# A change to a kernel

A Trainium2 kernel in raw Bass. Each change is traced through the code before it is run; then its result is given, and at the end why.

## The inputs

From the reference program:

~~~python
kernel_name = 'mk_xattn_seq_d4_seqx_r8_858b66'
~~~

The reference program's inputs, by name, type and shape:

~~~text
x: float32 [1, 1024, 128]
ctx_1024: float32 [1, 6404, 128]
mask_1x1xSxS_bk0: bool [1, 1, 1024, 1024]
L0_xattn_attn_norm_w: float32 [128]
L0_xattn_to_qkv_w: float32 [128, 3072]
L0_xattn_to_out_w: float32 [1024, 128]
L0_xattn_persist_mem: float32 [16, 16, 64]
L0_xattn_mem_pool_norm_w: float32 [128]
L0_xattn_to_mem_tokens_w: float32 [128, 128]
L0_xattn_ff_norm_w: float32 [128]
L0_xattn_ff_w1: float32 [128, 682]
L0_xattn_ff_b1: float32 [682]
L0_xattn_ff_w2: float32 [341, 128]
L0_xattn_ff_b2: float32 [128]
L1_xattn_Wq: float32 [128, 128]
L1_xattn_bq: float32 [128]
L1_xattn_Wk: float32 [128, 128]
L1_xattn_bk: float32 [128]
L1_xattn_Wv: float32 [128, 128]
L1_xattn_bv: float32 [128]
L1_xattn_Wo: float32 [128, 128]
L1_xattn_bo: float32 [128]
L1_xattn_W1: float32 [128, 512]
L1_xattn_b1: float32 [512]
L1_xattn_W2: float32 [512, 128]
L1_xattn_b2: float32 [128]
L2_xattn_Wq: float32 [128, 128]
L2_xattn_Wk: float32 [128, 128]
L2_xattn_Wv: float32 [128, 128]
L2_xattn_Wo: float32 [128, 128]
L2_xattn_bo: float32 [128]
L2_xattn_ln_gamma: float32 [128]
L2_xattn_ln_beta: float32 [128]
L3_xattn_sa_wq: float32 [128, 128]
L3_xattn_sa_bq: float32 [128]
L3_xattn_sa_wk: float32 [128, 128]
L3_xattn_sa_bk: float32 [128]
L3_xattn_sa_wv: float32 [128, 128]
L3_xattn_sa_bv: float32 [128]
L3_xattn_sa_wo: float32 [128, 128]
L3_xattn_sa_bo: float32 [128]
L3_xattn_ca_wq: float32 [128, 128]
L3_xattn_ca_bq: float32 [128]
L3_xattn_ca_wk: float32 [128, 128]
L3_xattn_ca_bk: float32 [128]
L3_xattn_ca_wv: float32 [128, 128]
L3_xattn_ca_bv: float32 [128]
L3_xattn_ca_wo: float32 [128, 128]
L3_xattn_ca_bo: float32 [128]
L3_xattn_ff_w1: float32 [128, 512]
L3_xattn_ff_b1: float32 [512]
L3_xattn_ff_w2: float32 [512, 128]
L3_xattn_ff_b2: float32 [128]
L3_xattn_ln1_g: float32 [128]
L3_xattn_ln1_b: float32 [128]
L3_xattn_ln2_g: float32 [128]
L3_xattn_ln2_b: float32 [128]
L3_xattn_ln3_g: float32 [128]
L3_xattn_ln3_b: float32 [128]
~~~

## The kernel

This version passes the check below. Parts that the changes do not touch are left out, as marked.

~~~python
# ... lines 1 to 3 stand in the diff
from concourse import mybir
F32 = mybir.dt.float32
BF16 = mybir.dt.bfloat16
U8 = mybir.dt.uint8
ACT = mybir.ActivationFunctionType
ALU = mybir.AluOpType
AX = mybir.AxisListType
P = 128
N = 1024
C = 128
H = 16
HD = C // H
M = 6404
TPI = 4
NPART = 3
NTILE = -(-M // P)
LAST_KEYS = M - (NTILE - 1) * P
CHUNK = 512
NCHUNK = -(-M // CHUNK)
K_RUNS = (3, 2, 1)
NTERM = sum(K_RUNS)
RUN_ROW = [1 + HD * sum(K_RUNS[:p]) for p in range(NPART)]
NR = 1 + NTERM * HD
VC = 3 * HD + 1
QT = N // P
HALF = 512
KRING = 3
KEY_DMAS = 16 * NPART
WV = HD + 1
KROWS = NTERM * HD
# ... lines 34 to 47 stand in the diff
PAIR_OF_ONES = float(np.uint32(0x3F803F80).view(np.float32))
SCALE = 1.0 / np.sqrt(np.float32(HD))
DH = 64
SEG = 64
NEX = 32
WK = SEG + NEX
NPAIR = H // 2
NSEG = N // SEG
# ... lines 56 to 69 left out
class Core:
    def __init__(self, nc, ctx):
        self.nc = nc
        self.ctx = ctx
        self.count = 0
# ... lines 75 to 82 left out
        self.rest_rows = [ctx.enter_context(nc.semaphore(f"rest_rows_{n}")) for n in range(3)]
        self.first_keys = [ctx.enter_context(nc.semaphore(f"first_keys_{n}")) for n in range(3)]
    def name(self, text):
        self.count += 1
        return f"{text}_{self.count}"
def scope_tools(k, ctx):
    nc = k.nc
    def sb(text, shape, dt=F32):
        return ctx.enter_context(nc.sbuf_tensor(k.name(text), shape, dt))
    def ps(text, shape):
        return ctx.enter_context(nc.psum_tensor(k.name(text), shape, F32))
    def sem(text):
        k.phase_sems.append(ctx.enter_context(nc.semaphore(k.name(text))))
        return k.phase_sems[-1]
# ... lines 97 to 107 left out
def linear(k, pieces, evacuate, on="vector", beside=None, beside_vector=None):
    nc = k.nc
    with ExitStack() as ctx:
        sb, ps, sem = scope_tools(k, ctx)
# ... lines 112 to 117 left out
        def _(pe):
            for n, (rows, cols, pairs) in enumerate(pieces):
                if n >= 4:
                    pe.wait_ge(bank_free, base + n - 3)
                for i, (w, a) in enumerate(pairs):
                    mm = pe.matmul(banks[n % 4][0:rows, 0:cols], w, a, start=(i == 0), stop=(i == len(pairs) - 1))
                mm.then_inc(product_ready, 1)
        def take(eng):
            for n, (rows, cols, _) in enumerate(pieces):
                eng.wait_ge(product_ready, base + n + 1)
                evacuate(eng, n, banks[n % 4][0:rows, 0:cols]).then_inc(bank_free, 1)
        if beside_vector is not None:
# ... lines 130 to 132 left out
        if beside is not None:
# ... lines 134 to 144 left out
def steps(k, on, fns):
    nc = k.nc
    with ExitStack() as ctx:
        _, _, sem = scope_tools(k, ctx)
# ... lines 149 to 152 left out
        def chain(eng):
            for n, f in enumerate(fns):
# ... lines 155 to 169 left out
def rms_norm(k, x, w, out, squares, root, n=N):
# ... lines 171 to 173 left out
    with ExitStack() as ctx:
        _, ps, sem = scope_tools(k, ctx)
        bank = [ps("mean", [P, HALF]) for _ in parts]
# ... lines 177 to 182 left out
        def _(pe):
            for c in parts:
                pe.wait_ge(squared, c + 1)
                pe.matmul(bank[c][:, 0:width], k.mean_w[:], cols(squares, c, width), start=True, stop=True)\
# ... lines 187 to 206 left out
        sb, ps, sem = scope_tools(k, ctx)
# ... lines 208 to 243 left out
def layer_norm(k, x, g, b, out, centred, root, beside=None):
    nc = k.nc
    with ExitStack() as ctx:
        sb, ps, sem = scope_tools(k, ctx)
        bank = [ps("mean", [P, HALF]) for _ in range(2)]
# ... lines 249 to 267 left out
        def _(pe):
            for c in range(2):
                pe.matmul(bank[c][:], k.mean_w[:], cols(x, c), start=True, stop=True).then_inc(mean_ready, 1)
# ... lines 271 to 288 left out
        def _(dve):
            for c in range(2):
                dve.wait_ge(mean_ready, c + 1)
                dve.tensor_tensor(cols(centred, c), cols(x, c), bank[c][:], ALU.subtract).then_inc(centred_ready, 1)
# ... lines 293 to 297 left out
            for c in range(2):
                dve.wait_ge(inverse_ready, c + 1)
                dve.wait_ge(squared, c + 1)
                dve.tensor_tensor(cols(centred, c), cols(centred, c), spread[c][:], ALU.mult).then_inc(scaled, 1)
def narrow_means(k, pe, power, squares, c):
    for t in range(4):
        mm = pe.matmul(power[c][:, t:t + 1], cols(squares, 4 * c + t, P), k.mean_w[:, 0:1], start=True, stop=True)
# ... lines 305 to 312 left out
    sb, _, _ = scope_tools(k, k.ctx)
# ... lines 314 to 326 left out
        _, _, sem = scope_tools(k, ctx)
        loaded = [sem("loaded") for _ in range(3)]
        constant = sem("constant")
# ... lines 330 to 346 left out
        for name, _, _ in named:
# ... lines 348 to 361 left out
    sb, _, _ = scope_tools(k, k.ctx)
# ... lines 363 to 365 left out
        sb, _, _ = scope_tools(k, lctx)
# ... lines 367 to 375 left out
def ring_keys(k, rows, h, base, lo=0, hi=M):
    at = ((h + base) % KRING) * M
    return k.key_ring[rows, at + lo:at + hi]
def load_keys(k, sp, h, base, k_parts, loaded):
    for half in range(2):
# ... lines 381 to 394 left out
        sb, _, _ = scope_tools(k, lctx)
# ... lines 396 to 437 left out
def project_values_and_keys(k, xn, wv, vs, wk, bk, k_parts, beside_vector):
    nc = k.nc
    with ExitStack() as ctx:
        sb, ps, sem = scope_tools(k, ctx)
        bank = [ps("v_product", [P, HALF]) for _ in range(4)]
# ... lines 443 to 455 left out
        def _(pe):
# ... lines 457 to 463 left out
            def keys(c):
                if c >= 4:
                    pe.wait_ge(rest_ready, c - 3)
                pe.matmul(kbank[c % 4][:, 0:chunk_width(c)], wk, k.ctx_t[:, CHUNK * c:CHUNK * c + chunk_width(c)],
                          start=True, stop=True).then_inc(k_product, 1)
# ... lines 469 to 473 left out
        def _(act):
# ... lines 475 to 478 left out
            for g in range(NSEG):
# ... lines 480 to 486 left out
                act.activation(vs[:, g, :], bank[g % 4][:], ACT.Copy).then_inc(copied, 1)
# ... lines 488 to 490 left out
        def _(dve):
# ... lines 492 to 496 left out
            for c in range(NCHUNK):
# ... lines 498 to 501 left out
                dve.scalar_tensor_tensor(out=rest[:, c % 3, 0:w], in0=kbank[c % 4][:, 0:w], scalar=bk,
                                         in1=part[:, 0, c % 3, 0:w], op0=ALU.add, op1=ALU.subtract).then_inc(rest_ready, 1)
# ... lines 504 to 508 left out
        def _(sp):
# ... lines 510 to 514 left out
            for b in range(3):
                sp.wait_ge(stored[b], 16 * NPART * len(range(b, NCHUNK, 3)))
def project_extra_values(k, mem_tok, wv, vx):
    nc = k.nc
    with ExitStack() as ctx:
        _, ps, sem = scope_tools(k, ctx)
        bank = ps("v_extra_product", [P, HALF])
# ... lines 522 to 530 left out
        def _(dve):
            dve.wait_ge(projected, 1)
            for half in range(2):
                rows = slice(DH * half + NEX, DH * (half + 1))
                dve.tensor_tensor(vx[rows, :], bank[rows, :], vx[rows, :], ALU.add)
def project_rotary(k, w_qkv, w_swap, xn, cos, sin, qp, kp):
    nc = k.nc
    jobs = [(kind, p, c) for p in range(H // 2) for kind in range(2) for c in range(2)]
    with ExitStack() as ctx:
        sb, ps, sem = scope_tools(k, ctx)
# ... lines 541 to 558 left out
        def _(dve):
            for n, (kind, p, c) in enumerate(jobs):
# ... lines 561 to 563 left out
                dve.tensor_tensor(by_cos[:, n % 2, :], plain[n % 2][:], cols(cos, c), ALU.mult).then_inc(turned, 1)
                dve.tensor_tensor(by_sin[:, n % 2, :], swapped[n % 2][:], cols(sin, c), ALU.mult).then_inc(turned, 1)
        @block.gpsimd
        def _(pool):
            for n, (kind, p, c) in enumerate(jobs):
# ... lines 569 to 573 left out
                pool.tensor_tensor(out, parts[0], parts[1], ALU.add).then_inc(summed, 1)
def windowed_attention(k, qp, kp, kx, vs, vx, mask):
    nc = k.nc
    with ExitStack() as ctx:
        sb, ps, sem = scope_tools(k, ctx)
# ... lines 579 to 582 left out
        pr = sb("probs", [P, 2, 2, QT, WK])
# ... lines 584 to 589 left out
        scores_ready = sem("scores_ready")
        masked_ready = sem("masked_ready")
        max_ready = sem("max_ready")
        exp_ready = sem("exp_ready")
# ... lines 594 to 614 left out
        def _(pe):
            def scores(p, c):
# ... lines 617 to 627 left out
                if c == 1:
                    mm.then_inc(scores_ready, 1)
            def turn(p, c):
# ... lines 631 to 639 left out
            def values(p, c):
# ... lines 641 to 644 left out
                for t in range(4):
                    for par in range(2):
                        for x in range(2):
                            at = P * t + SEG * par
# ... lines 649 to 653 left out
                for par in range(2):
                    for x in range(2):
                        rows = extra(x)
# ... lines 657 to 674 left out
        def _(dve):
            m3 = mask[:].unsqueeze(1).to_broadcast([P, QT, WK])
            def mask_and_maximum(p):
                dve.wait_ge(scores_ready, p + 1)
# ... lines 679 to 681 left out
                for x in range(2):
                    dve.scalar_tensor_tensor(out=pr[:, p % 2, x, :, :], in0=score[x][:, :, 0:WK], scalar=float(DH) ** -0.5,
                                             in1=m3, op0=ALU.mult, op1=ALU.add).then_inc(masked_ready, 1)
# ... lines 685 to 688 left out
            def normalise_pair(p):
                for x in range(2):
                    dve.wait_ge(exp_ready, QT * (2 * p + x + 1))
# ... lines 692 to 722 left out
        def _(act):
            def exps(p, x):
# ... lines 725 to 727 left out
                for t in range(QT):
                    act.activation(pr[:, p % 2, x, t, :], pr[:, p % 2, x, t, :], ACT.Exp, bias=nmax[:, p % 2, x, t:t + 1],
                                   accum_out=tot[:, p % 2, x, t:t + 1]).then_inc(exp_ready, 1)
# ... lines 731 to 746 left out
def project_windowed(k, w_o, o_pairs, k_parts, ones_row):
    nc = k.nc
    with ExitStack() as ctx:
        _, ps, sem = scope_tools(k, ctx)
        bank = [ps("o_product", [P, HALF]) for _ in range(2)]
# ... lines 752 to 768 left out
        def _(pe):
            for h in range(H):
                for par in range(2):
                    rows = slice(SEG * par, SEG * (par + 1))
# ... lines 773 to 785 left out
        sb, _, _ = scope_tools(k, lctx)
# ... lines 787 to 809 left out
def query_terms(k, src, w, bias, q_rows, rows_of, rest_fetched, whole=False):
    nc = k.nc
    with ExitStack() as ctx:
        sb, ps, sem = scope_tools(k, ctx)
        bank = [ps("q_product", [P, HALF]) for _ in range(2)]
# ... lines 815 to 827 left out
        def _(pe):
            for c in range(2):
                pe.matmul(bank[c][:], w, cols(src, c), start=True, stop=True).then_inc(projected, 1)
# ... lines 831 to 842 left out
        def _(dve):
            for c in range(2):
                dve.wait_ge(projected, c + 1)
                if bias is None:
                    dve.tensor_scalar(cols(qf, c), bank[c][:], float(SCALE), None, ALU.mult).then_inc(scaled, 1)
# ... lines 848 to 885 left out
        sb, ps, sem = scope_tools(k, ctx)
# ... lines 887 to 1011 left out
def self_attention(k, tk, ni, kb, qb, vb, k_parts, o_raw, mask, mask_bytes, any_key, next_k_parts):
# ... lines 1013 to 1015 left out
    with ExitStack() as ctx:
        sb, ps, sem = scope_tools(k, ctx)
# ... lines 1018 to 1021 left out
        pr = sb("probs", [P, 2 * TPI, HALF])
        pr_low = sb("probs_low", [P, 2 * TPI, HALF], BF16)
        mx = sb("chunk_max", [P, 2 * ni * QT])
        nmax = sb("neg_max", [P, QT], BF16)
        keys_loaded = sem("keys_loaded")
        scores_ready = sem("scores_ready")
        exp_ready = sem("exp_ready")
# ... lines 1029 to 1032 left out
        max_taken = sem("max_taken")
# ... lines 1034 to 1060 left out
        def _(sp):
            def load(h, at):
                for p, run_length in enumerate(K_RUNS):
                    rows = RUN_ROW[p]
# ... lines 1065 to 1072 left out
            with sp.Fori(KRING, H) as h:
                at = sp.snap((h % KRING) * nk)
                scored = sp.snap((h - KRING + 1) * (2 * TPI * ni))
                sp.wait_ge(scores_ready, scored)
# ... lines 1077 to 1079 left out
        def _(pe):
            def max_chunk(h, i, n0, units):
                kof = pe.snap((h % KRING) * nk + i * cw)
                qof = pe.snap(h * N)
                for u in units:
                    n = n0 + u
                    if not (isinstance(n, int) and n < 2):
                        pe.wait_ge(max_taken, n - 1)
# ... lines 1088 to 1117 left out
            def body(h, i, first, last, ahead):
# ... lines 1119 to 1123 left out
                for j in range(TPI):
                    for c in range(2):
                        n = 2 * TPI * g + 2 * j + c
                        if not (isinstance(n, int) and n < 2):
                            pe.wait_ge(exp_ready, n - 1)
# ... lines 1129 to 1133 left out
                        mm.then_inc(scores_ready, 1)
                    if ahead and not (last and ends(h)):
                        if last:
# ... lines 1137 to 1141 left out
                    if j >= LAG:
                        if first and j == LAG and not (isinstance(h, int) and h == 0):
                            pe.wait_ge(acc_taken, h)
                        values(TPI * g + j - LAG, j - LAG, first_tile=first and j == LAG)
                    elif not (first and isinstance(h, int) and h == 0):
                        values(TPI * g + j - LAG, TPI + j - LAG, last_tile=first and j == LAG - 1)
                    if last and ahead and j in (1, 2):
# ... lines 1149 to 1161 left out
        def _(act):
            def max_into_queries(h, part):
                act.wait_ge(max_turned, 2 * h + part + 1)
                act.activation(qb[0:1, bass.ds(h * N + part * HALF, HALF)], small[0:1, :], ACT.Copy)\
                   .then_inc(max_in_q, 1)
            def body(h, i, first, last, ahead):
                g = h * ni + i
                g = g if isinstance(g, int) else act.snap(g)
                for j in range(TPI):
                    tile = TPI * g + j
                    for c in range(2):
                        act.wait_ge(scores_ready, 2 * TPI * g + 2 * j + c + 1)
                        if c == 0 and not (isinstance(tile, int) and tile < TPI):
                            act.wait_ge(tile_used, tile - TPI + 1)
                        act.activation(pr[0:tk, 2 * j + c, :], sc_bank[c][0:tk, :], ACT.Exp).then_inc(exp_ready, 1)
                    if last and ahead and j in (1, 2):
# ... lines 1178 to 1182 left out
        def _(pool):
            def body(h, i, first, last, ahead):
# ... lines 1185 to 1187 left out
                for j in range(TPI):
                    pool.wait_ge(exp_ready, 2 * TPI * g + 2 * j + 1)
                    pool.tensor_tensor(pr_low[0:tk, 2 * j, 0:mine], pr[0:tk, 2 * j, 0:mine], high(2 * j, 0, mine),
# ... lines 1191 to 1193 left out
        def _(dve):
            def take_max(n, slot, i, u):
                dve.wait_ge(max_scores, n + 1)
                dve.tensor_reduce(mx[:, bass.ds(slot * (ni * QT) + i * QT + 2 * u, 2)], mx_bank[u % 2][:, :, 0:cw],
                                  AX.X, ALU.max).then_inc(max_taken, 1)
            def head_maximum(h, taken):
                dve.wait_ge(max_taken, taken)
# ... lines 1201 to 1203 left out
                dve.tensor_reduce(nmax[:], mx[:, bass.ds(slot * (ni * QT), ni * QT)].rearrange("p (i t) -> p t i", t=QT),
# ... lines 1205 to 1209 left out
            def low_part(tiles_before, slot, of_last_head=False):
                dve.wait_ge(exp_ready, 2 * tiles_before + 2)
                if of_last_head:
                    half, a = 2 * slot, HALF // 2
                    dve.tensor_tensor(pr_low[0:tk, half, a:HALF], pr[0:tk, half, a:HALF], high(half, a, HALF),
                                      ALU.subtract)
                half = 2 * slot + 1
                dve.tensor_tensor(pr_low[0:tk, half, 0:HALF], pr[0:tk, half, 0:HALF], high(half, 0, HALF),
                                  ALU.subtract).then_inc(low_dve, 1)
            def body(h, i, first, last, ahead):
                g = h * ni + i
                g = g if isinstance(g, int) else dve.snap(g)
                if last and ahead:
                    head_maximum(h + 1, TPI * (g + ni + 1))
                for j in range(TPI):
                    if first and j == LAG and not (isinstance(h, int) and h == 0):
                        take_acc(h - 1)
                    if not (first and j == 0 and isinstance(h, int) and h == 0):
                        low_part(TPI * g + j - 1, (j - 1) % TPI, of_last_head=not ahead and not (first and j == 0))
                    if ahead and not (last and ends(h)):
                        hm, im = (h + 2, 0) if last else (h + 1, i + 1)
# ... lines 1231 to 1242 left out
def normalised_output(k, o_raw, out_t, any_key):
    nc = k.nc
    with ExitStack() as lctx:
        sb, _, _ = scope_tools(k, lctx)
# ... lines 1247 to 1251 left out
        seen = any_key[:].unsqueeze(1).to_broadcast([P, H, QT])
        steps(k, "vector", [
            lambda e: e.tensor_tensor(total, total, seen, ALU.mult),
            lambda e: e.reciprocal(inv[:], total),
            lambda e: e.tensor_tensor(inv[:], inv[:], seen, ALU.mult),
            lambda e: e.tensor_tensor(o[:], v[:, :, :, HD + 1:2 * HD + 1], v[:, :, :, 2 * HD + 1:VC], ALU.add),
            lambda e: e.tensor_tensor(o[:], o[:], v[:, :, :, 0:HD], ALU.add),
            lambda e: e.tensor_tensor(oq[:].rearrange("p t (h d) -> p h t d", h=H), o[:],
                                      inv[:].unsqueeze(3).to_broadcast([P, H, QT, HD]), ALU.mult)])
        with ExitStack() as ctx:
            _, ps, sem = scope_tools(k, ctx)
            bank = [ps("turned", [P, HALF]) for _ in range(2)]
# ... lines 1264 to 1267 left out
            def _(pe):
                for t in range(QT):
                    pe.transpose(bank[t // 4][:, P * (t % 4):P * (t % 4 + 1)], oq[:, t, :], k.ident[:])\
                      .then_inc(turned, 1)
            @block.scalar
            def _(act):
                for c in range(2):
                    act.wait_ge(turned, 4 * (c + 1))
                    act.activation(cols(out_t, c), bank[c][:], ACT.Copy).then_inc(copied, 1)
def head_rows(half):
# ... lines 1278 to 1304 stand in the diff
        if op % 2 == 1 and op >= 3:
            ready = tiles_in(max(0, slots_through(op - 2) - 2 * VALUE_LAG))
            for _ in range(2):
                next_head = total > 0 and total % NTILE == 0
                if total < ready and not (next_head and op < head_end + HEAD_GAP):
                    total += 1
                    if total % NTILE == 0:
                        head_end = op
        done.append(total)
    return done
AHEAD_EVERY = 4
def cross_attention(k, layer, base, qb, vb, k_parts, o_whole, wv, wo, bo, bv, tails_d, early=(), ahead=None, following=None):
    nc = k.nc
    tiles_by = tiles_through()
    with ExitStack() as ctx:
        sb, ps, sem = scope_tools(k, ctx)
        sc = ps("scores", [P, 3, HALF])
        mxb = ps("max_scores", [P, 2, 2, CHUNK])
        acc = ps("values_sum", [P, HALF])
        pr = sb("probs", [P, RING, HALF])
        mx = sb("chunk_max", [P, 2, NCHUNK, 2, QT // 2])
# ... lines 1326 to 1331 stand in the diff
        last_out = sb("last_out", [P, QBLOCK])
        tails = sb("tails", [P, 5, P])
        tails_loaded = sem("tails_loaded")
        v_product = sem("v_product")
        v_copied = sem("v_copied")
        v_ones = sem("v_ones")
        keys_loaded = [sem("keys_loaded") for _ in range(KRING)]
        max_scores = sem("max_scores")
# ... lines 1340 to 1345 stand in the diff
        acc_zeroed = sem("acc_zeroed")
        acc_taken = sem("acc_taken")
        o_stored = [sem("o_stored") for _ in range(2)]
        fetched = sem("fetched")
        inverted = sem("inverted")
        scaled = sem("scaled")
        normed = sem("normed")
        last_total = sem("last_total")
# ... lines 1354 to 1364 left out
        spare = qb[:, H * HALF:]
        rest = spare[:, 0:4 * CHUNK].bitcast(F32).rearrange("p (s n) -> p s n", s=2)
        part = spare[:, 4 * CHUNK:(4 + NPART * 4) * CHUNK].rearrange("p (t s n) -> p t s n", t=NPART, s=4)
        tail_op = next(n for n in range(NOPS) if entries_through(n) == NENTRY)
        def keys(rows, h, lo, hi):
            return ring_keys(k, rows, h, base, lo, hi)
        @block.sync
        def _(sp):
            def max_rows(h):
                sp.wait_ge(max_taken, turn_entry(h) + 1)
                for half in range(2):
                    row = 64 * half + KROWS
                    sp.dma_start(qb[row:row + 1, HALF * h:HALF * (h + 1)].rearrange("o (j p) -> o j p", p=P),
# ... lines 1378 to 1381 left out
            def fetch_sums(h):
                sp.wait_ge(o_stored[h % 2], 16 * (h // 2 + 1))
                rows = slice(HD * h, HD * (h + 1))
                by_block = o_whole[h].rearrange("(b r) q -> r b q", b=4)
                sp.dma_start(sums[rows, :].rearrange("r (b q) -> r b q", b=4), by_block[0:HD]).then_inc(fetched, 16)
                sp.dma_start(totals[rows, :].rearrange("r (b q) -> r b q", b=4),
# ... lines 1388 to 1390 left out
            sp.dma_start(tails[:, 1:5, :], tails_d[1 + 4 * layer:5 + 4 * layer].rearrange("b p n -> p b n"))\
# ... lines 1392 to 1394 left out
            for h in range(H):
                if h + 2 < H:
                    if h >= 1:
                        sp.wait_ge(scores_ready, op_of_slot(HEAD_SLOTS * h - 1) + 1)
# ... lines 1399 to 1406 left out
            if ahead is not None:
                for c in range(NCHUNK):
                    sp.wait_ge(next_low, c + 1)
                    store_key_terms(sp, ahead[2], part, c, c % 4, next_stored[c % 4])
            sp.wait_ge(fetched, 32 * (H - 1))
            if ahead is not None:
                for b in range(4):
                    sp.wait_ge(next_stored[b], 16 * NPART * len(range(b, NCHUNK, 4)))
            if following is not None:
                for h in range(2):
                    load_keys(k, sp, h, following, ahead[2], k.first_keys[layer + 1])
# ... lines 1418 to 1434 stand in the diff
                        pe.wait_ge(k.rest_rows[layer], 32)
                    pe.wait_ge(keys_loaded[h % KRING], 16 * 2 * NPART * (h // KRING + (1 if h % KRING == 2 else 0)))
                for half in range(2):
                    rows = head_rows(half)
                    mm = pe.matmul(mxb[:, w % 2, half, 0:width], qb[rows, HALF * h + P * j:HALF * h + P * (j + 1)],
                                   keys(rows, h, MAX_CHUNK * c, MAX_CHUNK * c + width), start=True, stop=True)
                mm.then_inc(max_scores, 1)
            def value_projection(c):
                if c >= 3:
                    pe.wait_ge(v_copied, c - 2)
                if c < NCHUNK - 1:
                    for t in range(4):
                        o = CHUNK * c + P * t
                        mm = pe.matmul(sc[:, c % 3, P * t:P * (t + 1)], k.ctx_t[:, o:o + P], wv, start=True, stop=True)
                else:
                    o = CHUNK * c
                    for t in range(2):
                        pe.matmul(sc[:, c % 3, P * t:P * (t + 1)], k.ctx_t[:, o + P * t:o + P * (t + 1)], wv,
                                  start=True, stop=True)
                    for half in range(2):
# ... lines 1455 to 1479 stand in the diff
                tail = t == NTILE - 1
                g = HEAD_SLOTS * h + 2 * t
                pe.wait_ge(exp_ready, op_of_slot(g if tail else g + 1) + 1)
                if t == 0 and h >= 1:
                    pe.wait_ge(acc_taken, h)
                for b in range(4):
                    rows = slice(32 * (b // 2), 32 * (b // 2) + LAST_KEYS) if tail else slice(0, P)
                    slot = (g if tail else g + b // 2) % RING
                    mm = pe.matmul(acc[32 * b:32 * b + WV, 0:QBLOCK], vb[rows, h, t, :],
                                   pr[rows, slot, QBLOCK * (b % 2):QBLOCK * (b % 2 + 1)],
                                   start=(t == 0), stop=tail, skip_group_check=True)
                mm.then_inc(tile_used, 1)
            def next_key_product(c):
                if c >= NCHUNK:
                    return
                if c == 0:
                    pe.wait_ge(max_taken, NENTRY)
# ... lines 1497 to 1499 left out
                pe.matmul(mxb[:, c // 2 % 2, c % 2, 0:w], ahead[0], k.ctx_t[:, CHUNK * c:CHUNK * c + w],
                          start=True, stop=True).then_inc(next_product, 1)
            for u in range(HEAD_UNITS + LEAD):
                max_step(u)
                if u % 4 == 1 and u // 4 < NCHUNK:
                    value_projection(u // 4)
            pe.wait_ge(acc_zeroed, 1)
            pe.wait_ge(v_copied, NCHUNK + 1)
            pe.wait_ge(v_ones, 1)
            for n in range(NOPS):
# ... lines 1510 to 1512 left out
                for w in range(entries_through(n - 1) if n else HEAD_UNITS + LEAD, entries_through(n)):
                    max_step(w)
                if ahead is not None and n > tail_op and (n - tail_op) % AHEAD_EVERY == 1:
                    next_key_product((n - tail_op) // AHEAD_EVERY)
            for i in range(tiles_by[NOPS - 1], H * NTILE):
                values(i)
            for c in range(2):
                pe.wait_ge(normed, c + 1)
                pe.matmul(mxb[:, 0, c, 0:HALF], wo[0:HD * (H - 1), :], cols(sums, c)[0:HD * (H - 1)], start=True, stop=False,
# ... lines 1522 to 1524 left out
            pe.matmul(mxb[:, 1, 0, 0:QBLOCK], tails[:, 0, :], acc_s[:, (H - 1) % 2, :], start=True, stop=True)\
              .then_inc(last_total, 1)
            pe.wait_ge(last_normed, 1)
            for b in range(4):
                mm = pe.matmul(mxb[:, 0, b // 2, QBLOCK * (b % 2):QBLOCK * (b % 2 + 1)], tails[:, 1 + b, :], last_out[:],
# ... lines 1530 to 1533 left out
        def _(act):
            def place(dst_rows, t0, count, src):
                return act.activation(vb[dst_rows, :, t0:t0 + count, 0:HD].rearrange("p h t d -> p t h d"),
                                      src.rearrange("p (t h d) -> p t h d", t=count, h=H), ACT.Copy)
            for c in range(NCHUNK - 1):
                act.wait_ge(v_product, c + 1)
                place(slice(0, P), 4 * c, 4, sc[:, c % 3, :]).then_inc(v_copied, 1)
            c = NCHUNK - 1
            act.wait_ge(v_product, NCHUNK)
            place(slice(0, P), 4 * c, 2, sc[:, c % 3, 0:2 * P])
            for half in range(2):
                rows = slice(32 * half, 32 * half + LAST_KEYS)
                place(rows, NTILE - 1, 1, sc[rows, c % 3, 2 * P:3 * P]).then_inc(v_copied, 1)
            def take_values(h):
                act.wait_ge(tile_used, NTILE * (h + 1))
                if h >= 2:
                    act.wait_ge(o_stored[h % 2], 16 * (h // 2))
                act.activation(acc_s[:, h % 2, :], acc[:, 0:QBLOCK], ACT.Copy).then_inc(acc_taken, 1)
# ... lines 1552 to 1579 stand in the diff
                dve.tensor_reduce(mx[:, h % 2, c, :, j], mxb[:, w % 2, :, 0:width], AX.X, ALU.max)\
                   .then_inc(max_taken, 1)
                if u == HEAD_UNITS - 1:
                    dve.wait_ge(max_taken, w + 1)
                    dve.tensor_reduce(nmax[:], mx[:, h % 2].rearrange("p c g j -> p (g j) c"), AX.X, ALU.max,
                                      negate=True).then_inc(head_max, 1)
            def next_key_terms(c):
                wk, bk, _ = ahead
                width, slot = chunk_width(c), c % 4
                src = mxb[:, c // 2 % 2, c % 2, 0:width]
                first, second, third = (part[:, t, slot, 0:width] for t in range(NPART))
# ... lines 1591 to 1594 left out
                if bk is None:
                    dve.tensor_copy(first, src).then_inc(next_high, 1)
                else:
                    dve.tensor_scalar(first, src, bk, None, ALU.add).then_inc(next_high, 1)
                dve.wait_ge(next_high, c + 1)
                if bk is None:
                    dve.tensor_tensor(left, src, first, ALU.subtract).then_inc(next_rest, 1)
                else:
                    dve.scalar_tensor_tensor(out=left, in0=src, scalar=bk, in1=first, op0=ALU.add, op1=ALU.subtract)\
                       .then_inc(next_rest, 1)
                dve.wait_ge(next_rest, c + 1)
# ... lines 1606 to 1611 stand in the diff
            if ahead is not None:
                for c in range(NCHUNK):
                    next_key_terms(c)
            heads = slice(0, HD * (H - 1))
            dve.wait_ge(fetched, 32 * (H - 1))
            for c in range(2):
                dve.reciprocal(cols(totals, c)[heads], cols(totals, c)[heads]).then_inc(inverted, 1)
            for c in range(2):
                dve.wait_ge(inverted, c + 1)
                scale = dve.tensor_tensor(cols(sums, c)[heads], cols(sums, c)[heads], cols(totals, c)[heads], ALU.mult)
                scale.then_inc(normed if bv is None else scaled, 1)
                if bv is not None:
                    dve.wait_ge(scaled, c + 1)
                    dve.tensor_scalar(cols(sums, c)[heads], cols(sums, c)[heads], bv[heads], None, ALU.add).then_inc(normed, 1)
            dve.wait_ge(last_total, 1)
            dve.reciprocal(last_inverse[:], mxb[:, 1, 0, 0:QBLOCK]).then_inc(last_inverted, 1)
            dve.wait_ge(last_inverted, 1)
            scale = dve.tensor_tensor(last_out[:], acc_s[:, (H - 1) % 2, :], last_inverse[:], ALU.mult)
            scale.then_inc(last_normed if bv is None else last_scaled, 1)
            if bv is not None:
                dve.wait_ge(last_scaled, 1)
                dve.tensor_scalar(last_out[:], last_out[:], k.last_bias[:, layer:layer + 1], None, ALU.add)\
                   .then_inc(last_normed, 1)
            for c in range(2):
                dve.wait_ge(out_ready, c + 1)
                dve.scalar_tensor_tensor(out=cols(k.x, c), in0=mxb[:, 0, c, 0:HALF], scalar=bo, in1=cols(k.x, c),
                                         op0=ALU.add, op1=ALU.add)
def ffn_weights(k, ctx, layer, w1_d, b1_d, w2_d):
    sb, _, _ = scope_tools(k, ctx)
    w1, w2, b1 = sb("w1", [P, FF]), sb("w2", [P, FF // P, C]), sb("b1", [P, FF // P])
    loads = [(layer + "_w1", w1[:], w1_d), (layer + "_w2", w2[:], w2_d.rearrange("(g r) n -> r g n", r=P)),
             (layer + "_b1", b1[:], b1_d)]
    for name, _, _ in loads:
        k.arrived[name] = k.ctx.enter_context(k.nc.semaphore(k.name("arrived_" + name)))
    return (layer, w1, b1, w2), loads
def ffn(k, x_in, weights, b2, gelu):
    layer, w1, b1, w2 = weights
    with ExitStack() as lctx:
        sb, _, _ = scope_tools(k, lctx)
        hid = sb("hidden", [P, FF // P, N])
        await_loads(k, layer + "_w1", layer + "_w2", layer + "_b1")
        jobs = [(g, c) for c in range(2) for g in range(FF // P)]
        fn = ACT.Gelu_apprx_tanh if gelu else ACT.Relu
# ... lines 1655 to 1657 left out
        linear(k, [(P, HALF, [(w2[:, g, :], hid[:, g, HALF * c:HALF * (c + 1)]) for g in range(FF // P)])
                   for c in range(2)],
               lambda e, n, b: e.scalar_tensor_tensor(out=cols(k.x, n), in0=b, scalar=b2, in1=cols(k.x, n),
                                                      op0=ALU.add, op1=ALU.add))
def project_residual(k, o_t, w, b):
    linear(k, halves(P, w, o_t), lambda e, n, bank: e.scalar_tensor_tensor(
        out=cols(k.x, n), in0=bank, scalar=b, in1=cols(k.x, n), op0=ALU.add, op1=ALU.add))
def program(nc, d, out):
    with ExitStack() as ctx:
        k = Core(nc, ctx)
        q_rows = nc.dram_tensor("q_rows", [2, KROWS, H, HALF], BF16).ap()
        k_parts = [nc.dram_tensor(f"k_parts_{n}", [H, NPART, HD, M], BF16).ap() for n in range(3)]
# ... lines 1670 to 1673 left out
        sb, _, _ = scope_tools(k, ctx)
        kb = k.key_ring
        qb = k.queries
        hn = sb("normed", [P, N])
        o_t = hn
        def attend(layer, prefix, src, w, bq, bo, bv, early=(), ahead=None):
            base = 0 if layer == 0 else 1
            with ExitStack() as c2:
                vb = scope_tools(k, c2)[0]("values", [P, H, NTILE, WV])
                query_terms(k, src, k.w[prefix + w[0]], bq, q_rows, qb, k.rest_rows[layer])
                cross_attention(k, layer, base, qb, vb, k_parts[layer], o_whole, k.w[prefix + w[1]], k.w[prefix + w[2]],
                                bo, bv, d["tails"], early, ahead, following=1 if layer == 0 else None)
# ... lines 1686 to 1693 left out
        with ExitStack() as c2:
# ... lines 1695 to 1699 left out
            def turn_mask(m, raw, name):
                def work(pool):
                    if name == "mask_qk":
                        pool.memset(qb[:].bitcast(F32), 0.0)
                        pool.memset(kb[0:1, 0:KRING * N].bitcast(F32), PAIR_OF_ONES)
                    pool.wait_ge(k.arrived[name], 16)
                    pool.tensor_scalar(m[:].rearrange("p (t n) -> p t n", t=QT), raw[:], -1.0, BIG, ALU.add, ALU.mult)
# ... lines 1707 to 1719 left out
            query_terms(k, hn, k.w["L3_xattn_sa_wq"], v["L3_xattn_sa_bq"], q_rows, qb, k.self_rows, whole=True)
            key_value_terms(k, hn, P, 2, k.w["L3_xattn_sa_wk"], v["L3_xattn_sa_bk"], k.w["L3_xattn_sa_wv"],
                            d["bv_sa"], k_self, vb)
            self_attention(k, P, 2, kb, qb, vb, k_self, o_raw, (m_qk, m_kq), bytes_qk, any_key, k_parts[2])
# ... lines 1724 to 1757 left out
    for half in range(2):
# ... lines 1759 to 1812 left out
~~~

## The check

Each version is built for the chip and then run in the instruction-level simulator with its race detector on. The run must end, and the outputs must be finite and agree with the reference within bounds. A version can fail by a data race, a semaphore race, a deadlock, NaN or inf, wrong values, a read of memory that it has not written, or a refusal by the build. The simulator fills memory that was never written with NaN and refuses most reads of bytes that still belong to an earlier tile.

## Change 1, to the kernel above

~~~diff
--- before.py
+++ after.py
@@ -1,3 +1,4 @@
+import itertools
 from contextlib import ExitStack
 import numpy as np
 import concourse.bass as bass
@@ -34,14 +35,17 @@
 FIRST_ROW = [HD * sum(K_RUNS[:p]) for p in range(NPART)]
 HEAD_SLOTS = 2 * (NTILE - 1) + 1
 HEAD_UNITS = 4 * NCHUNK
-NOPS = 2 * (H * HEAD_SLOTS // 3) + (1 if H * HEAD_SLOTS % 3 else 0)
 RING = 15
 MAX_CHUNK = 494
 VALUE_LAG = 2
 HEAD_GAP = 2
 LEAD = 6
 TURN_AFTER = 2
-NENTRY = H * (HEAD_UNITS + 1)
+FOLD_A, FOLD_B = 10, 11
+FOLD_AT = (12, 26, 40)
+NFOLD = len(FOLD_AT)
+HEAD_ENTRIES = HEAD_UNITS - NFOLD + 1
+NENTRY = HEAD_UNITS + (H - 1) * HEAD_ENTRIES + 1
 QBLOCK = 256
 LAG = 2
 BIG = 1.0e30
@@ -1278,27 +1282,58 @@
     return slice(64 * half, 64 * half + KROWS)
 def score_rows(half):
     return slice(64 * half, 64 * half + KROWS + 1)
+def head_entries():
+    entries = [("unit", 4 * c + j) for c in range(NCHUNK) for j in range(4)
+               if not (c in (FOLD_A, FOLD_B) and j < NFOLD)]
+    entries.insert(TURN_AFTER, ("turn", None))
+    for j, at in enumerate(FOLD_AT):
+        entries.insert(at, ("fold", j))
+    return entries
+ENTRIES = head_entries()
+def fold_entry(f):
+    return HEAD_UNITS + f // NFOLD * HEAD_ENTRIES + FOLD_AT[f % NFOLD]
+def fold_due(f):
+    return HEAD_SLOTS * (fold_entry(f) - HEAD_UNITS - LEAD) // HEAD_ENTRIES - 8
+def score_ops():
+    ops, g, f, pair = [], 0, 0, True
+    while g < H * HEAD_SLOTS:
+        if not pair:
+            ops.append(("exp", g, 1, 2))
+            g += 1
+        elif f < NFOLD * (H - 1) and fold_due(f) <= g:
+            ops.append(("difference", f, 0, 0))
+            f += 1
+        else:
+            count = 2 if g + 1 < H * HEAD_SLOTS and g % RING != RING - 1 else 1
+            ops.append(("exp", g, count, 0))
+            g += count
+        pair = not pair
+    return ops
+OPS = score_ops()
+NOPS = len(OPS)
+SLOTS_THROUGH = list(itertools.accumulate(count for _, _, count, _ in OPS))
+OP_OF_SLOT = [n for n, (_, _, count, _) in enumerate(OPS) for _ in range(count)]
+OP_OF_FOLD = [n for n, op in enumerate(OPS) if op[0] == "difference"]
 def slots_through(op):
-    return 3 * ((op + 1) // 2) + (2 if op % 2 == 0 else 0)
+    return SLOTS_THROUGH[op]
 def op_of_slot(g):
-    return 2 * (g // 3) + (1 if g % 3 == 2 else 0)
-def slots_of_op(op):
-    return range(slots_through(op) - (2 if op % 2 == 0 else 1), slots_through(op))
+    return OP_OF_SLOT[g]
 def tiles_in(slots):
     return NTILE * (slots // HEAD_SLOTS) + (slots % HEAD_SLOTS) // 2
 def entries_through(op):
     slots = slots_through(op)
     last = NENTRY if slots > HEAD_SLOTS * (H - 2) + HEAD_SLOTS - 9 else NENTRY - 1
-    return min(last, HEAD_UNITS + LEAD + -(-(HEAD_UNITS + 1) * slots // HEAD_SLOTS))
+    return min(last, HEAD_UNITS + LEAD + -(-HEAD_ENTRIES * slots // HEAD_SLOTS))
 def max_entry(w):
     if w < HEAD_UNITS:
-        return 0, w
-    h, v = (w - HEAD_UNITS) // (HEAD_UNITS + 1) + 1, (w - HEAD_UNITS) % (HEAD_UNITS + 1)
-    if h == H or v == TURN_AFTER:
-        return h - 1, None
-    return h, (v if v < TURN_AFTER else v - 1)
+        return 0, "unit", w
+    h, v = (w - HEAD_UNITS) // HEAD_ENTRIES + 1, (w - HEAD_UNITS) % HEAD_ENTRIES
+    if h == H:
+        return h - 1, "turn", None
+    kind, u = ENTRIES[v]
+    return (h - 1 if kind == "turn" else h), kind, u
 def turn_entry(h):
-    return NENTRY - 1 if h == H - 1 else HEAD_UNITS + h * (HEAD_UNITS + 1) + TURN_AFTER
+    return NENTRY - 1 if h == H - 1 else HEAD_UNITS + h * HEAD_ENTRIES + TURN_AFTER
 def tiles_through():
     done, total, head_end = [], 0, 0
     for op in range(NOPS):
@@ -1326,6 +1361,7 @@
         nmax = sb("neg_max", [P, QT], BF16)
         nrow = sb("neg_max_rows", [QT, P], BF16)
         acc_s = sb("values_sum_s", [P, 2, QBLOCK])
+        gain = sb("gain", [P, 2, MAX_CHUNK])
         sums = sb("sums", [P, N])
         totals = sb("totals", [P, N])
         last_inverse = sb("last_inverse", [P, QBLOCK])
@@ -1340,6 +1376,7 @@
         max_taken = sem("max_taken")
         head_max = sem("head_max")
         rows_loaded = sem("rows_loaded")
+        negated = sem("negated")
         scores_ready = sem("scores_ready")
         exp_ready = sem("exp_ready")
         tile_used = sem("tile_used")
@@ -1418,17 +1455,19 @@
         @block.tensor
         def _(pe):
             def max_step(w):
-                h, u = max_entry(w)
+                h, kind, u = max_entry(w)
                 if w >= 2:
                     pe.wait_ge(max_taken, w - 1)
-                if u is None:
+                if kind == "turn":
                     pe.wait_ge(head_max, h + 1)
                     pe.matmul(mxb[0:QT, w % 2, 0, 0:P], nmax[:], k.ident_b[:], start=True, stop=True)\
                       .then_inc(max_scores, 1)
                     return
-                c, j = u // 4, u % 4
+                c, j = (FOLD_A, u) if kind == "fold" else (u // 4, u % 4)
                 width = min(MAX_CHUNK, M - MAX_CHUNK * c)
-                if u == 0 and h < 2:
+                if kind == "fold":
+                    pass
+                elif u == 0 and h < 2:
                     pe.wait_ge(k.first_keys[layer], 16 * (2 * NPART * 2 + (2 if layer == 0 else 0)))
                 elif u == 0:
                     if h == 2:
@@ -1455,25 +1494,42 @@
                         mm = pe.matmul(sc[32 * half:32 * half + LAST_KEYS, c % 3, 2 * P:3 * P], k.ctx_t[:, M - LAST_KEYS:M],
                                        wv, start=True, stop=True)
                 mm.then_inc(v_product, 1)
-            def score_slot(g):
+            def difference(f):
+                h, j = f // NFOLD + 1, f % NFOLD
+                a, b = MAX_CHUNK * FOLD_A, MAX_CHUNK * FOLD_B
+                if f == 0:
+                    pe.wait_ge(negated, 2)
+                for half in range(2):
+                    rows, q = head_rows(half), slice(HALF * h + P * j, HALF * h + P * (j + 1))
+                    pe.matmul(sc[:, half, 0:MAX_CHUNK], qb[rows, q], keys(rows, h, b, b + MAX_CHUNK), start=True, stop=False)
+                for half in range(2):
+                    rows, q = head_rows(half), slice(HALF * h + P * j, HALF * h + P * (j + 1))
+                    mm = pe.matmul(sc[:, half, 0:MAX_CHUNK], spare[rows, q], keys(rows, h, a, a + MAX_CHUNK),
+                                   start=False, stop=True)
+                return mm
+            def score_slot(g, bank):
                 h, x = g // HEAD_SLOTS, g % HEAD_SLOTS
                 q = slice(HALF * h, HALF * (h + 1))
                 if x < 2 * (NTILE - 1):
                     rows, t = score_rows(x % 2), x // 2
-                    return pe.matmul(sc[:, g % 3, :], keys(rows, h, P * t, P * (t + 1)), qb[rows, q],
+                    return pe.matmul(sc[:, bank, :], keys(rows, h, P * t, P * (t + 1)), qb[rows, q],
                                      start=True, stop=True)
                 for half in range(2):
                     rows = score_rows(half)
-                    mm = pe.matmul(sc[32 * half:32 * half + LAST_KEYS, g % 3, :], keys(rows, h, M - LAST_KEYS, M),
+                    mm = pe.matmul(sc[32 * half:32 * half + LAST_KEYS, bank, :], keys(rows, h, M - LAST_KEYS, M),
                                    qb[rows, q], start=True, stop=True)
                 return mm
             def score_op(n):
                 if n >= 2:
                     pe.wait_ge(exp_ready, n - 1)
-                for g in slots_of_op(n):
+                kind, first, count, bank = OPS[n]
+                if kind == "difference":
+                    difference(first).then_inc(scores_ready, 1)
+                    return
+                for g in range(first, first + count):
                     if g % HEAD_SLOTS == 0:
                         pe.wait_ge(rows_loaded, 32 * (g // HEAD_SLOTS + 1))
-                    mm = score_slot(g)
+                    mm = score_slot(g, bank + g - first)
                 mm.then_inc(scores_ready, 1)
             def values(i):
                 h, t = i // NTILE, i % NTILE
@@ -1552,28 +1608,46 @@
             for n in range(NOPS):
                 if n >= 1 and tiles_by[n - 1] % NTILE == 0 and tiles_by[n - 1] > (tiles_by[n - 2] if n >= 2 else 0):
                     take_values(tiles_by[n - 1] // NTILE - 1)
-                slots = slots_of_op(n)
+                kind, a, count, bank = OPS[n]
                 act.wait_ge(scores_ready, n + 1)
-                if slots[-1] >= RING:
-                    freed = slots[-1] - RING
+                if kind == "difference":
+                    if a >= 1:
+                        act.wait_ge(max_taken, fold_entry(a - 1) + 1)
+                    act.activation(gain[:], sc[:, 0:2, 0:MAX_CHUNK], ACT.Relu).then_inc(exp_ready, 1)
+                    continue
+                freed = a + count - 1 - RING
+                if freed >= 0:
                     act.wait_ge(tile_used, NTILE * (freed // HEAD_SLOTS) + freed % HEAD_SLOTS // 2 + 1)
-                a, b = slots[0], slots[-1] + 1
-                act.activation(pr[:, a % RING:a % RING + b - a, :], sc[:, a % 3:a % 3 + b - a, :], ACT.Exp)\
+                act.activation(pr[:, a % RING:a % RING + count, :], sc[:, bank:bank + count, :], ACT.Exp)\
                    .then_inc(exp_ready, 1)
             for h in range(tiles_by[NOPS - 2] // NTILE, H):
                 take_values(h)
         @block.gpsimd
         def _(pool):
             pool.memset(vb[:, :, :, HD:WV], 1.0).then_inc(v_ones, 1)
+            pool.wait_ge(k.rest_rows[layer], 32)
+            for half in range(2):
+                pool.tensor_scalar(spare[head_rows(half), :], qb[head_rows(half), 0:H * HALF], -1.0, None, ALU.mult)\
+                    .then_inc(negated, 1)
         @block.vector
         def _(dve):
             def take_entry(w):
-                h, u = max_entry(w)
+                h, kind, u = max_entry(w)
                 dve.wait_ge(max_scores, w + 1)
-                if u is None:
+                if kind == "turn":
                     if h >= 1:
                         dve.wait_ge(rows_loaded, 32 * h)
+                    else:
+                        dve.memset(mx[:, 0, FOLD_B, :, 0:NFOLD], -BIG)
                     dve.tensor_copy(nrow[:], mxb[0:QT, w % 2, 0, 0:P]).then_inc(max_taken, 1)
+                    return
+                if kind == "fold":
+                    dve.wait_ge(exp_ready, OP_OF_FOLD[NFOLD * (h - 1) + u] + 1)
+                    for half in range(2):
+                        fold = dve.tensor_tensor_reduce(
+                            out=gain[:, half, :], in0=mxb[:, w % 2, half, 0:MAX_CHUNK], in1=gain[:, half, :], scale=1.0,
+                            scalar=-BIG, op0=ALU.add, op1=ALU.max, accum_out=mx[:, h % 2, FOLD_A, half, u:u + 1])
+                    fold.then_inc(max_taken, 1)
                     return
                 c, j = u // 4, u % 4
                 width = min(MAX_CHUNK, M - MAX_CHUNK * c)
@@ -1606,6 +1680,7 @@
                 dve.tensor_copy(second, left).then_inc(next_middle, 1)
                 dve.wait_ge(next_middle, c + 1)
                 dve.tensor_tensor(third, left, second, ALU.subtract).then_inc(next_low, 1)
+            dve.memset(mx[:, 1, FOLD_B, :, 0:NFOLD], -BIG)
             dve.memset(acc[:], 0.0).then_inc(acc_zeroed, 1)
             for w in range(NENTRY):
                 take_entry(w)
~~~

### Trace

1. Hunks in order.
- Import: `itertools`.
- Constants: `NOPS` goes; `FOLD_A, FOLD_B = 10, 11`, `FOLD_AT = (12, 26, 40)`, `HEAD_ENTRIES`, new `NENTRY`.
- Schedule: `ENTRIES`, `fold_entry`, `fold_due`, `OPS` and tables; `max_entry` returns a kind.
- New SBUF `gain` [P, 2, 494] fp32; semaphore `negated`.
- PE `max_step`: fold writes `mxb[:, w % 2]` from chunk 10.
- PE `difference`: `sc` banks 0, 1 from `qb` and `spare`; `score_slot` takes a bank.
- ACT: Relu `sc` to `gain`; exp indexed by `OPS`.
- Pool: `spare` = minus `qb`, increments `negated`.
- DVE: memset of `mx[:, 0, 11]`, fold `tensor_tensor_reduce`.
- DVE: memset of `mx[:, 1, 11]` at the start.

2. Numbers. NTILE 51, HEAD_SLOTS 101, NCHUNK 13, HEAD_UNITS 52. HEAD_ENTRIES 50: 52 − 6 units + 1 turn + 3 folds = 50. NENTRY = 52 + 750 + 1 = 803. Inserts in ascending order leave turn at 2, folds at 12, 26, 40; v = 0 is still unit 0, v = 49 unit 51. Folds 0..44 serve heads 1..15. Chunk 11 spans 5434..5928, below M = 6404. max(s_A + relu(s_B − s_A)) = max(s_A, s_B), and `head_rows` excludes the max row.

3. `OPS` by hand. Even ops use banks 0-1, odd ops bank 2, as before. Op 0: slots 0,1; op 1: slot 2; op 2: 3,4. `fold_entry(0)` = 64, `fold_due(0)` = 101·6//50 − 8 = 4. After op 3 g = 6, so op 4 is difference 0, op 5 slot 6, op 6 slots 7,8, op 10 slots 13,14. A pair at g % 15 = 14 drops to count 1, so `pr[:, a % RING:a % RING + count]` never passes 15. Bank reuse: `pe.wait_ge(exp_ready, n - 1)` covers op n − 2, and Relu also increments `exp_ready`. Each difference half has `start=True` then `start=False` in its own bank of 494 columns.

4. Does a fold entry deadlock behind its difference? Entry 64 issues once 58 + ceil(50·slots/101) ≥ 65, slots ≥ 13, op 10; difference 0 is op 4. In general difference f issues at the first even op with g ≥ floor(s) − 8, s = 101(e − 58)/50, within 2 slots of that, and the entry needs slots > s. Last: f = 44, e = 52 + 700 + 40 = 792, due 1482 − 8 = 1474; entry needs slots ≥ 1483. PE issues the difference first. ACT's `wait_ge(max_taken, fold_entry(a - 1) + 1)`: for a = 1, entry 64 issued at slot 13, difference 1 due at 40 − 8 = 32. Gaps of 14 or 22 entries are 28+ slots, against the 8-slot lead. No cycle.

5. Keys for the difference. `difference` has no key wait. Fold 0: `first_keys` was awaited at entry 52 in the prologue (entries 0..57). Fold 3 (h = 2): e = 114, due 113 − 8 = 105; entry 102 (u = 0, waits `keys_loaded`) issues at slots ≥ 89, earlier on PE. Reloading head h's ring slot waits `scores_ready` for head h's last slot, after those differences. Ordered.

6. Pool's read of `qb[head_rows(half), 0:H*HALF]`. It waits `rest_rows[layer] ≥ 32`, the same value PE waits for at h = 2; earlier heads come from the preceding `query_terms` block. Rows 0..47 and 64..111 (KROWS 48); the `max_rows` DMA writes rows 48 and 112, disjoint. Start partitions 0 and 64, SBUF only, bf16 negation exact. Two increments, PE waits `negated ≥ 2` at f = 0; the two instructions write disjoint rows and 2 needs both. `spare[rows, q]` reaches column 8064; output shape must equal 8192 columns, and the width of `k.queries` is left out. `part` alone needs 16·512 = 8192, consistent with that width.

7. `spare` is also `rest` and `part`. Does `next_key_terms` overwrite while a difference reads? DVE runs it after all `take_entry`, including fold 44, which waits `exp_ready` for Relu 44, which waited `scores_ready` for difference 44. Differences are earlier matmuls in PE order, so all reads and Pool's write precede it. Does `spare` still carry anything from `query_terms` when Pool writes? Those lines are left out.

8. `gain`. Written by Relu, read and rewritten by DVE after `wait_ge(exp_ready, OP_OF_FOLD[...] + 1)`; index 3(h − 1) + u = f. Next Relu waits `max_taken` past the previous fold entry. Half 0's instruction has no increment, but half 1 follows on DVE; the Trainium skill (PSUM — Partial Sum Buffer) gives the VectorE queue as strict FIFO, and the two halves are disjoint. Operands: one PSUM input, one SBUF input, fp32 accumulator, [P, 1]. Whether the builder offers `tensor_tensor_reduce` with these arguments the Trainium skill does not say. The fold writes and reads `mxb[:, w % 2]` under the usual `max_taken ≥ w − 1` and `max_scores ≥ w + 1`.

9. `mx[:, 1, 11, :, 0:3]`. Memset at DVE start, never written again (odd heads skip those units). Read by the head-1 reduce at entry 101 after `dve.wait_ge(max_taken, w + 1)`; those increments come from later DVE instructions. PE also waits `acc_zeroed` from the next memset. Closed.

10. `mx[:, 0, 11, :, 0:3]`. Head 0 writes real maxima there at entries 44..46. At entry 51: `dve.wait_ge(max_taken, 52)`, then `tensor_reduce(nmax, mx[:, 0]...)` reads the slab, `then_inc(head_max, 1)`. Entries 52, 53 write `mx[:, 1]`. Entry 54 is the turn of h = 0: `dve.wait_ge(max_scores, 55)`, then the memset. Is write-after-read ordered? PE's entry 54 does `pe.wait_ge(head_max, 1)` before its matmul, which makes increment 55 of `max_scores`. So reduce completes, then PE matmul, then memset. The earlier writes at 44..46 precede by the `max_taken ≥ 52` wait. The next read is head 2's reduce at entry 151, after waits on increments from later DVE instructions, the first being the `tensor_copy` right behind the memset. Without the reset, stale head-0 maxima would enter even heads; the reset removes them before head 2. Column j = 3 of chunks 10, 11 is still written by units 43, 47; `mx[.., 10, half, 0:3]` by folds, whose `max_taken` increments count toward 102, 152.

11. Value and ring pacing. `tiles_through` adds 2 tiles per odd op at most, against 1.5 per pair normally. ACT at op n needs tile of slot ≤ slots − 16; PE values need slots_through(op − 2) − 4, and wait `exp_ready` of older ops. At a head boundary HEAD_GAP delays one odd op: lag about 3 + 4 + 3 + rounding 2 = 12 slots of 15; differences lower the slot rate, easing catch-up. `take_values` indexes `tiles_by` unchanged. The lines issuing `values` in the loop are left out.

12. `rows_loaded` for head h + 1 at slot 101(h + 1): turn of h + 1 is entry 54 + 50(h + 1), issued when ceil(50s/101) ≥ 50(h + 1) − 3, s ≈ 101(h + 1) − 8, earlier. Last turn 802 at slots > 1506, before 1515. `gain` adds 3952 bytes; the total cannot be formed.

13. Weighing. No printed line yields a certain fault. The riskiest accesses are the memset at entry 54, closed by `pe.wait_ge(head_max, h + 1)` through `max_scores`, and the reuse of `gain`, closed by `act.wait_ge(max_taken, fold_entry(a - 1) + 1)`. Remaining risks: builder refusal of the fused reduce or SBUF space, and a detector objection to memsets without increments. The forecast is a pass.

Verdict before the run: it passes the check (chance of passing: 62 in 100).

### Result

The version failed with a data race.

~~~text
RaceCondition: Serialization hazard (Pool instruction with Q7 core 4 writing SBUF partitions 64-79 then Pool instruction with Q7 core 0 writing SBUF partitions 64-79): the earlier instruction is Pool instruction #58 and engine Pool is only synchronized with Pool instructions through #57 when the current instruction issues; two Q7 cores both reading, or both writing, the same 16 SBUF partitions at the same time can corrupt data and hang the Pool engine (seen on trn2 hardware). Make the Pool engine wait for the earlier instruction's completion before it issues the current one.
Earlier instruction:
I-16336 :  PL Memset out=[dt.float32@values_168_set+8:[[7344, 128], [9, 816]]] mode=Const constant=1065353216  update:S[v_ones_201]++1
Current instruction:
I-16339 :  PL TensorScalarPtr out=[dt.bfloat16@queries_9_set+1056768:[[16384, 48], [1, 8192]]] in=[dt.bfloat16@queries_9_set+1048576:[[16384, 48], [1, 8192]], -1] op0=AluOpType.mult reverse0=False op1=AluOpType.bypass reverse1=False apply_transpose=False is_tensor_scalar_addr=False is_scalar_tensor_tensor=False is_tensor_tensor_scan=False negate_second_output=False  update:S[negated_209]++1
~~~

## Trying a fix

The message pairs Pool #58, the `values_168_set` memset of 128 partitions that raises `v_ones`, with the new `queries_9_set` multiply. Its output offset 1056768 is 64·16384 + 8192, so it is the `half` = 1 pass over partitions 64-111. Cores count from an operand's start: partitions 64-79 belong to core 4 in the memset and to core 0 in the multiply. The change put these multiplies behind the memset, and `rest_rows` says nothing of the memset's completion. The `half` = 0 pass starts at 0 and keeps the memset's cores; the two passes touch disjoint partitions. A repair can make Pool wait for `v_ones` to reach 1, its only increment, before the `half` = 1 pass. Before the loop is simplest. The printed Pool lines in `turn_mask`, `windowed_attention` and `self_attention` show no similar pair.

~~~diff
--- before.py
+++ after.py
@@ -1626,4 +1626,5 @@
         def _(pool):
             pool.memset(vb[:, :, :, HD:WV], 1.0).then_inc(v_ones, 1)
+            pool.wait_ge(v_ones, 1)
             pool.wait_ge(k.rest_rows[layer], 32)
             for half in range(2):
~~~

The memset itself raises `v_ones`, so the new wait ends when all its cores have finished, and both multiplies issue after that. The memset waits for nothing, so no deadlock arises, and PE already waits for the same count of 1. No space is added. What stays open is a fault that the stop hid: `spare` against left-out lines, the in-place fold on `gain`, or the bounds. Those orders recount as closed, so a pass is more likely. Chance of passing: 77 in 100.

The patched version passed the check.

The run confirms that holding Pool for `v_ones` cures the fault; the patched version was not run on a chip. Half 0 did not need the wait, so its overlap with the memset is given up; a wait inside the loop before half 1 would also do. "The printed Pool lines in `turn_mask`, `windowed_attention`" is wrong on one name: `windowed_attention` prints none. `project_rotary` does, with operands left out.

## Why change 1 failed

The case turns on a rule about cores, not bytes: two Q7 cores must not both write, or both read, the same 16 partitions at once. It comes from the message, and the cores are counted from the operand's start partition. Here even the tensors differ. In the passing kernel the memset was the block's only Pool instruction, so nothing stood behind it.

The Trainium skill (GPSIMD Engine Reference) agrees that consecutive Pool instructions are no barrier between cores. On trn2, such a meeting has been seen to corrupt data and hang the engine, as the message says; whether the cores meet depends on timing.

The trace in hindsight. Step 6 examined the negation's operands and its `rest_rows` wait, noted "Start partitions 0 and 64, SBUF only", and, among Pool instructions, compared only its two halves: "the two instructions write disjoint rows". No step visited its neighbour on Pool, the memset of `vb` directly above. The trace took disjoint bytes as sufficient and never asked which Q7 core serves which partitions. The printed code showed the ingredients: a 128-partition Pool write, then a Pool write starting at partition 64 (`head_rows(1)`), with `v_ones` awaited only by PE. Step 13 therefore left Pool out of its risks, and its "No printed line yields a certain fault" is false: the unordered pair stands in the printed lines.

Step 4 miscounts: `slots_through` runs 2, 3, 5, 6, 6, 7, 9, 10, 12, 13, so 13 slots are reached at op 9, not op 10; difference 0 at op 4 still comes first. The message confirms the 8192-column `spare` that step 6 left open. The increment-free `mx` memsets and the fused reduce, doubted in steps 8 and 13, stand unchanged in the patched version, which passed.

To carry over. When a change adds a Pool instruction behind another in raw Bass, compare their partition ranges and start partitions as well as their bytes. If both write, or both read, common partitions that different cores serve, as when the operands start at different partitions, check that Pool's later instruction is held until the earlier one has completed, for example by a wait on its completion semaphore or on a later increment that depends on it, even for different tensors. The same holds where the later one reads what another core wrote in the earlier one.
